# Start-up loads with batch-group-major input layouts, and a re-split of the last round's normalisation between the Scalar, Vector and GpSimd engines

A Trainium2 kernel in raw Bass, reviewed for correctness before it was run.

## The reference

~~~python
import numpy as np
import jax
import jax.numpy as jnp
def _softmax(x, axis=-1):
    return jax.nn.softmax(x, axis=axis)
def _gelu(x):
    return jax.nn.gelu(x, approximate=True)
def _silu(x):
    return jax.nn.silu(x)
def _sigmoid(x):
    return jax.nn.sigmoid(x)
def _layernorm(x, axis=-1, eps=1e-05):
    m = jnp.mean(x, axis=axis, keepdims=True)
    v = jnp.var(x, axis=axis, keepdims=True)
    return (x - m) / jnp.sqrt(v + eps)
def _scatter_add(tgt, idx, src, axis=0):
    return tgt.at[idx].add(src)
def _segment_sum(src, seg, n):
    return jax.ops.segment_sum(src, seg, n)
kernel_name = 'mk_adj_resnorm_d1_adj_r2_10e70f'
def setup_inputs(seed: int=0):
    np.random.seed(seed)
    _w = jnp.asarray
    def _rec_inputs():
        import jax
        import jax.numpy as jnp
        _gk = jax.random.key(seed)
        x = 7.22e-05 + 1 * jax.random.normal(jax.random.fold_in(_gk, 1), (64, 128, 256), jnp.float32)
        _a = jax.random.bernoulli(jax.random.fold_in(_gk, 2), 0.125, (128, 128))
        _a = jnp.logical_or(_a, jnp.swapaxes(_a, -1, -2))
        _a = jnp.logical_or(_a, jnp.eye(128, dtype=bool))
        _af = _a.astype(jnp.float32)
        _af = _af * jax.random.uniform(jax.random.fold_in(_gk, 3), (128, 128), jnp.float32, 0.05, 0.00390622)
        adj = _af
        return (x, adj)
    x, adj = _rec_inputs()
    def _L0_gnn_setup():
        import jax, jax.numpy as jnp
        import numpy as np
        B, N, D, T = (64, 128, 256, 3)
        def _lin(v, W, b):
            return jnp.einsum('...i,oi->...o', v, W) + b
        key = jax.random.key(seed)
        ks = jax.random.split(key, 12)
        s2 = 1.0 / np.sqrt(2 * D)
        s1 = 1.0 / np.sqrt(D)
        return {'x': jax.random.normal(ks[0], (B, N, D), jnp.float32), 'in_mat': jax.random.uniform(ks[1], (N, N), jnp.float32) / N, 'out_mat': jax.random.uniform(ks[2], (N, N), jnp.float32) / N, 'w3_w': jax.random.normal(ks[3], (D, 2 * D), jnp.float32) * s2, 'w3_b': jnp.zeros((D,), jnp.float32), 'u3_w': jax.random.normal(ks[4], (D, D), jnp.float32) * s1, 'u3_b': jnp.zeros((D,), jnp.float32), 'w4_w': jax.random.normal(ks[5], (D, 2 * D), jnp.float32) * s2, 'w4_b': jnp.zeros((D,), jnp.float32), 'w5_w': jax.random.normal(ks[6], (D, 2 * D), jnp.float32) * s2, 'w5_b': jnp.zeros((D,), jnp.float32), 'u5_w': jax.random.normal(ks[7], (D, D), jnp.float32) * s1, 'u5_b': jnp.zeros((D,), jnp.float32)}
    _L0_gnn_all = _L0_gnn_setup()
    _L0_gnn_in = {k: v for k, v in _L0_gnn_all.items() if k in ('w3_w', 'w3_b', 'u3_w', 'u3_b', 'w4_w', 'w4_b', 'w5_w', 'w5_b', 'u5_w', 'u5_b')}
    del _L0_gnn_all
    return {'x': x, 'adj': adj, 'L0_gnn_w3_w': _L0_gnn_in['w3_w'], 'L0_gnn_w3_b': _L0_gnn_in['w3_b'], 'L0_gnn_u3_w': _L0_gnn_in['u3_w'], 'L0_gnn_u3_b': _L0_gnn_in['u3_b'], 'L0_gnn_w4_w': _L0_gnn_in['w4_w'], 'L0_gnn_w4_b': _L0_gnn_in['w4_b'], 'L0_gnn_w5_w': _L0_gnn_in['w5_w'], 'L0_gnn_w5_b': _L0_gnn_in['w5_b'], 'L0_gnn_u5_w': _L0_gnn_in['u5_w'], 'L0_gnn_u5_b': _L0_gnn_in['u5_b']}
def reference(x, adj, L0_gnn_w3_w, L0_gnn_w3_b, L0_gnn_u3_w, L0_gnn_u3_b, L0_gnn_w4_w, L0_gnn_w4_b, L0_gnn_w5_w, L0_gnn_w5_b, L0_gnn_u5_w, L0_gnn_u5_b):
    import jax
    import jax.numpy as jnp
    def _L0_gnn_ref(x, in_mat, out_mat, w3_w, w3_b, u3_w, u3_b, w4_w, w4_b, w5_w, w5_b, u5_w, u5_b):
        import jax, jax.numpy as jnp
        import numpy as np
        B, N, D, T = (64, 128, 256, 3)
        def _lin(v, W, b):
            return jnp.einsum('...i,oi->...o', v, W) + b
        h = x
        for _ in range(T):
            a_in = jnp.einsum('nm,bmd->bnd', in_mat, h)
            a_out = jnp.einsum('nm,bmd->bnd', out_mat, h)
            av = jnp.concatenate([a_in, a_out], axis=-1)
            z = jax.nn.sigmoid(_lin(av, w3_w, w3_b) + _lin(h, u3_w, u3_b))
            r = jax.nn.sigmoid(_lin(av, w4_w, w4_b) + _lin(h, u3_w, u3_b))
            hv = jnp.tanh(_lin(av, w5_w, w5_b) + _lin(r * h, u5_w, u5_b))
            h = (1.0 - z) * h + z * hv
        return h
    x = _layernorm(x + _L0_gnn_ref(x, adj, adj, L0_gnn_w3_w, L0_gnn_w3_b, L0_gnn_u3_w, L0_gnn_u3_b, L0_gnn_w4_w, L0_gnn_w4_b, L0_gnn_w5_w, L0_gnn_w5_b, L0_gnn_u5_w, L0_gnn_u5_b), axis=-1)
    return x
_drawn_inputs = setup_inputs
def setup_inputs(seed=0):
    import zlib
    import numpy as np
    out = dict(_drawn_inputs(seed))
    spreads = {'L0_gnn_w3_b': (0.0, 0.442),
     'L0_gnn_u3_b': (0.0, 0.387),
     'L0_gnn_w4_b': (0.0, 0.8),
     'L0_gnn_w5_b': (0.0, 0.1),
     'L0_gnn_u5_b': (0.0, 0.1)}
    factors = {'L0_gnn_w4_w': 3.296}
    for name, (base, spread) in spreads.items():
        noise = np.random.default_rng([zlib.crc32(name.encode()), seed]).standard_normal(out[name].shape)
        drawn = base * np.exp(spread * noise) if base else spread * noise
        out[name] = jnp.asarray(drawn.astype(out[name].dtype))
    for name, factor in factors.items():
        out[name] = (out[name] * factor).astype(out[name].dtype)
    return out
~~~

## The kernel before

This version passed the check below.

Parts that the change does not touch are left out, as marked.

~~~python
from contextlib import ExitStack
import concourse.bass as bass
from concourse import mybir
F32 = mybir.dt.float32
F32R = mybir.dt.float32r
ALU = mybir.AluOpType
ACT = mybir.ActivationFunctionType
STEPS = 3
SLOTS = 4
P = 128
EPS = 1e-5
def build(nc, x_rows, x_nodes, x_cols, adj_t, w3_t, w4_t, w5_t, u3_t, u5_t, biases, out_rows):
    N, B, D = out_rows.shape
    ROWS = 512
    GB = ROWS // N
    C = D // P
    HB = GB // 2
    HALF = ROWS // 2
    FR = STEPS * SLOTS
    ROUNDS = B // (GB * SLOTS)
    BLK = 32
    QUADS = P // BLK
    LINE = C * GB * BLK
    WIDE = QUADS * LINE
    DMA = 16
    assert N == P and C == 2 and GB == 4 and ROUNDS * GB * SLOTS == B
    turned_h = [nc.dram_tensor(f"turned_h{k}", [P, QUADS, LINE], F32).ap() for k in range(2)]
    turned_a = nc.dram_tensor("turned_a", [P, QUADS, LINE], F32).ap()
    ctx = ExitStack()
    with ctx:
        def sb(name, shape, dt=F32):
            return ctx.enter_context(nc.sbuf_tensor(name, shape, dt))
        def ps(name):
            return ctx.enter_context(nc.psum_tensor(name, [P, 2, ROWS], F32))
        def sem(name):
            return ctx.enter_context(nc.semaphore(name))
# ... lines 37 to 48 left out
        BZ, BR, BV = range(3)
# ... lines 50 to 92 left out
            return t[:, :, :].rearrange("p c (b q s) -> p q (c b) s", q=QUADS, s=BLK)
        def by_batch(bank):
            return bank.rearrange("p (b d) -> p b d", b=HB)
        w_loaded = [sem(f"w_loaded{k}") for k in range(5)]
        adjT_loaded, bias_loaded = sem("adjT_loaded"), sem("bias_loaded")
        ident_zero, ident_ready, neg_half_ready = sem("ident_zero"), sem("ident_ready"), sem("neg_half_ready")
        wsum_ready, bias_ready = sem("wsum_ready"), sem("bias_ready")
        wt_hi_ready, wt_lo_ready = sem("wt_hi_ready"), sem("wt_lo_ready")
        x_loaded = [sem(f"x_loaded{k}") for k in range(2)]
        rows_first = [sem(f"rows_first{hf}") for hf in range(2)]
        stored = [sem(f"stored{k}") for k in range(2)]
        xT_loaded = [sem(f"xT_loaded{q}") for q in range(SLOTS)]
        xT_first = [sem(f"xT_first{c}") for c in range(C)]
        xh_ready = [sem(f"xh_ready{q}") for q in range(SLOTS)]
        moved = [sem(f"moved{q}") for q in range(SLOTS)]
        stats_ready = [sem(f"stats_ready{q}") for q in range(SLOTS)]
        meanvar_ready = [sem(f"meanvar_ready{q}") for q in range(SLOTS)]
        var_eps_ready = [sem(f"var_eps_ready{q}") for q in range(SLOTS)]
        neg_mean_ready = [sem(f"neg_mean_ready{q}") for q in range(SLOTS)]
# ... lines 112 to 132 left out
        rh_lo_ready = sem("rh_lo_ready")
        vpre_ready = sem("vpre_ready")
        v_ready = sem("v_ready")
        d_ready = sem("d_ready")
        zd_ready = sem("zd_ready")
        h_ready = sem("h_ready")
        tail_zpre, tail_z, tail_zd, tail_h = sem("tail_zpre"), sem("tail_z"), sem("tail_zd"), sem("tail_h")
        tail_d = sem("tail_d")
        tail_normed = [sem(f"tail_normed{b}") for b in range(GB)]
        tail_stored = sem("tail_stored")
        pool_passed, dve_passed = sem("pool_passed"), sem("dve_passed")
        def frames(i, j):
            return FR * i + (j + 1)
        def moves(i, j):
            return QUADS * DMA * (STEPS * i + j // SLOTS + 1)
        def parks(i, j):
            return DMA * (FR // 2 * i + j // 2 + 1)
        def turn(i, q):
            return SLOTS // 2 * i + (q // 2 + 1)
        def split_aggregates(i, j):
# ... lines 153 to 165 left out
        PREPARED = (U3, W4, W5, W3, U5)
        SUMMED = {W4: 1, W5: 2, W3: 4}
        def weight(k):
            return square[k - U3] if k in (U3, U5) else wsum[k]
        def y_bank(q, b):
            if q == SLOTS - 2:
                return by_batch(ps_a[:, b // HB, :])[:, b % HB, :]
            if b < HB:
                return ps_g[0][:, b, 0:D]
            return ps_v[:, b - HB, 0:D]
        block = ctx.enter_context(nc.Block())
        @block.sync
        def _(sp):
            def load_cols(i, q):
                sp.dma_start(xT[q][:, :, :], x_cols[:, bass.ds(SLOTS * i + q, 1), :, :]
                             .rearrange("p g c r -> p (g c) r")).then_inc(xT_loaded[q], DMA)
            def load_rows(i, q):
                sp.dma_start(flat(x_in[q % 2][:, :, :, :, :]),
                             x_rows[:, bass.ds(SLOTS * i + q, 1), :].rearrange("p g x -> p (g x)"))\
                  .then_inc(x_loaded[q % 2], DMA)
            def reload_rows(i, q):
                oi, oq = (i, q - 2) if q >= 2 else (i - 1, q + 2)
                sp.wait_ge(hn_lo_ready, split_aggregates(oi, oq))
                load_rows(i, q)
            def park_h(i, j):
                sp.wait_ge(hb_ready, frames(i, j))
                sp.dma_start(turned_h[j % 2], hb[j % 2][:, :, :]).then_inc(hb_parked[j % 2], DMA)
            def move_h(i, j):
                sp.wait_ge(hb_parked[j % 2], parks(i, j))
                for n in range(QUADS):
                    sp.dma_start(hn[j % SLOTS][n * BLK:(n + 1) * BLK, :, :, :, :].rearrange("r f c b i -> r f (c b i)"),
                                 turned_h[j % 2][:, n, :].rearrange("(f r) x -> r f x", f=QUADS))\
                      .then_inc(moved[j % SLOTS], DMA)
            def park_a(i, j):
                sp.wait_ge(ab_ready, split_aggregates(i, j))
                sp.dma_start(turned_a, ab[:, :, :]).then_inc(ab_parked, DMA)
            def move_a(i, j, first=False):
# ... lines 203 to 205 left out
                for f in range(QUADS):
                    sp.dma_start(aT[f * BLK:(f + 1) * BLK, :, :],
                                 turned_a[:, f, :].rearrange("(n r) x -> r n x", n=QUADS)).then_inc(a_moved, DMA)
            def store(i, q):
                sp.wait_ge(normed[q], GB * (i + 1))
                sp.dma_start(out_rows[:, bass.ds((SLOTS * i + q) * GB, GB), :],
                             y[q % 2][:, :, :]).then_inc(stored[q % 2], DMA)
            def frame(i, j, carry, refill, second=True):
                if refill and j == FR - 1:
# ... lines 215 to 228 left out
                    load_cols(bi + 1, bj % SLOTS)
                if refill and j in (4, 5):
                    reload_rows(i + 1, j - 4)
            for k in range(2):
                sp.sem_inc(stored[k], DMA)
            wide_in = [w3_t, w4_t, w5_t]
            def load_wide(k):
                sp.dma_start(wide[k][:, :, :, :], wide_in[k]).then_inc(w_loaded[k], DMA)
            sp.dma_start(adjT[:, :], adj_t).then_inc(adjT_loaded, DMA)
            for hf in range(2):
                part = slice(hf * HB, (hf + 1) * HB)
                sp.dma_start(x_first[0][:, part, :], x_nodes[:, part, :]).then_inc(rows_first[hf], DMA)
            for c in range(C):
                sp.dma_start(xT[0][:, c, :], x_cols[:, 0, c, :]).then_inc(xT_first[c], DMA)
            load_wide(W4)
            sp.dma_start(bias_in[:, :, :], biases).then_inc(bias_loaded, DMA)
            load_wide(W5)
            load_wide(W3)
            sp.dma_start(x_first[1][:, :, :], x_nodes[:, GB:2 * GB, :]).then_inc(rows_second, DMA)
            load_cols(0, 1)
            sp.dma_start(square[1][:, :, :], u5_t).then_inc(w_loaded[U5], DMA)
            load_rows(0, 2)
            load_cols(0, 2)
            load_rows(0, 3)
            load_cols(0, 3)
            park_a(0, 2)
            move_a(0, 2, first=True)
            EARLY = SLOTS
# ... lines 257 to 259 left out
                for j in range(EARLY, FR):
                    frame(i - 1, j, True, True)
                for j in range(EARLY):
                    frame(i, j, True, True)
            last = ROUNDS - 1
            for j in range(EARLY, FR - 1):
                frame(last, j, True, False, second=j + 2 < FR)
            for q in (0, 1, 2):
                store(last, q)
            for b in range(HB):
                sp.wait_ge(tail_normed[b], 1)
            sp.dma_start(out_rows[:, B - GB:B - GB + HB, :], y_tail[:, 0:HB, :]).then_inc(tail_stored, DMA)
            sp.wait_ge(tail_normed[GB - 1], 1)
            sp.dma_start(out_rows[:, B - 1:B, :], y_tail[:, GB - 1:GB, :]).then_inc(tail_stored, DMA)
            sp.wait_ge(stored[0], DMA * (SLOTS // 2 * ROUNDS + 1))
            sp.wait_ge(stored[1], DMA * (SLOTS // 2 * ROUNDS))
            sp.wait_ge(tail_stored, DMA * 3)
        @block.tensor
        def _(pe):
            def product(dst, lhs_hi, lhs_lo, rhs_hi, rhs_lo, first, last):
                nc.tensor.matmul(dst, lhs_lo, rhs_hi, start=first, stop=False, skip_group_check=True)
                nc.tensor.matmul(dst, lhs_hi, rhs_lo, start=False, stop=False, skip_group_check=True)
                return nc.tensor.matmul(dst, lhs_hi, rhs_hi, start=False, stop=last, skip_group_check=True)
            def dense(dst, k, oc, hi, lo, start, stop):
                for kc in range(C):
                    cols = slice(oc * P, (oc + 1) * P)
                    done = product(dst[:, oc, :], wt_hi[k][:, kc, cols], wt_lo[k][:, kc, cols],
                                   hi[:, kc, :], lo[:, kc, :], start and kc == 0, stop and kc == C - 1)
                return done
            def first_aggregate(j):
                if j == 1:
                    pe.wait_ge(rows_second, DMA)
                for hf in range(2):
                    if j == 0:
                        pe.wait_ge(rows_first[hf], DMA)
                    bank = by_chunk(ps_a[:, hf, :])
                    for bb in range(HB):
                        b = hf * HB + bb
                        for c in range(C):
                            done = nc.tensor.matmul(bank[:, c, bb * N:(bb + 1) * N],
                                                    x_first[j][:, b, c * P:(c + 1) * P],
                                                    adjT[:, :], start=True, stop=True)
                    done.then_inc(a_ready, 1)
            def aggregate(i, j, first=False):
# ... lines 304 to 347 left out
            def weight_ready(k):
                pe.wait_ge(wt_hi_ready, PREPARED.index(k) + 1)
                pe.wait_ge(wt_lo_ready, PREPARED.index(k) + 1)
            def part(dst, w, k, oc, kc, state, start, stop):
                return nc.tensor.matmul(dst[:, oc, :], w[k][:, kc, oc * P:(oc + 1) * P], state[:, kc, :],
                                        start=start, stop=stop, skip_group_check=True)
            def first_u():
                pe.wait_ge(wt_hi_ready, PREPARED.index(U3) + 1)
                for kc in range(C):
                    pe.wait_ge(hT_hi_ready, kc + 1)
                    for oc in range(C):
                        part(ps_g[0], wt_hi, U3, oc, kc, hT_hi, kc == 0, False)
                    pe.wait_ge(wt_lo_ready, PREPARED.index(U3) + 1)
                    for oc in range(C):
                        part(ps_g[0], wt_lo, U3, oc, kc, hT_hi, False, False)
# ... lines 363 to 366 left out
            def first_dense(dst, k, start, stop, done):
# ... lines 368 to 377 left out
                for oc in range(C):
                    for kc in range(C):
                        end = part(dst, wt_lo, k, oc, kc, aT_hi, False, stop and kc == C - 1)
                    if done:
                        end.then_inc(done, 1)
            def keep_warm(n):
                for _ in range(n):
                    nc.tensor.transpose(ps_g[0][:, 0, 0:P], ident[:, :], ident[:, :])
            def first_round():
                pe.wait_ge(ident_ready, 1)
                keep_warm(20)
                pe.wait_ge(adjT_loaded, DMA)
                first_aggregate(0)
                first_u()
                first_dense(ps_g[0], W4, False, True, rpre_ready)
                first_dense(ps_v, W5, True, False, None)
                pe.wait_ge(r_ready, C)
                first_dense(ps_g[0], W3, False, True, zpre_ready)
                first_aggregate(1)
                update_product(0, 1, False)
# ... lines 398 to 438 left out
            def last_output(c):
# ... lines 440 to 442 left out
                if c == C - 1:
                    done.then_inc(y_transposed, 1)
            def last_part(source, c, start):
                for b in range(HB, GB):
                    done = nc.tensor.matmul(y_bank(SLOTS - 1, b)[:, c * P:(c + 1) * P],
# ... lines 448 to 462 left out
                        pe.wait_ge(tail_z, oc + 1)
                    last_gate_z(oc, hf)
            pe.wait_ge(z_ready, C * frames(last, FR - 2))
            for c in range(C):
                pe.wait_ge(tail_h, c + 1)
                last_output(c)
                if c == 0:
                    pe.wait_ge(d_ready, C * frames(last, FR - 1))
                    pe.wait_ge(xh_ready[SLOTS - 1], last + 1)
                    for k in range(C):
                        last_part(xT[SLOTS - 1], k, True)
            for c in range(C):
                pe.wait_ge(tail_zd, C + c + 1)
                last_part(dz, c, False)
        @block.scalar
        def _(act):
            def first_a_high(j, hf):
                act.wait_ge(a_ready, 2 * frames(0, j) - 1 + hf)
                nc.scalar.copy(half(aT_hi, hf), by_chunk(ps_a[:, hf, :])).then_inc(a_hi_ready, 1)
            def a_high(i, j):
                act.wait_ge(a_moved, QUADS * DMA * split_aggregates(i, j))
                nc.scalar.copy(quads_first(aT_hi), by_block(aT)).then_inc(a_hi_ready, 2)
            def hn_high(i, j):
# ... lines 486 to 488 left out
                else:
                    act.wait_ge(moved[j % SLOTS], moves(i, j - SLOTS))
                    src = hn[j % SLOTS]
                nc.scalar.copy(hn_hi[:, :], flat(src[:, :, :, :, :])).then_inc(hn_hi_ready, 1)
            def h_high(i, j, c, first=False):
                if first:
                    act.wait_ge(xT_first[c], DMA)
                elif j < SLOTS:
                    act.wait_ge(xT_loaded[j], xT_loads(i, j))
                else:
                    act.wait_ge(h_ready, C * frames(i, j - SLOTS) - 1 + c)
                nc.scalar.copy(hT_hi[:, c, :], h_of(j)[:, c, :]).then_inc(hT_hi_ready, 1)
            def tanh_v(i, j):
                for oc in range(C):
                    act.wait_ge(vpre_ready, C * frames(i, j) - 1 + oc)
                    nc.scalar.activation(ps_v[:, oc, :], ps_v[:, oc, :], ACT.Tanh,
                                         bias=bias[:, BV, oc:oc + 1]).then_inc(v_ready, 1)
            def normalise(i, q):
                act.wait_ge(shift_ready[q], i + 1)
                act.wait_ge(stored[q % 2], DMA * turn(i, q))
                for b in range(GB):
                    nc.scalar.activation(y[q % 2][:, b, :].rearrange("p (c f i) -> p f c i", c=C, f=QUADS),
                                         hn[q][:, :, :, b, :], ACT.Identity, bias=shift[q][:, b:b + 1],
                                         scale=rstd[q][:, b:b + 1]).then_inc(normed[q], 1)
            def frame(i, j, carry, following, second, first=False):
                if carry or j > 0:
                    tanh_v(*frame_before(i, j))
                for oc in range(C):
# ... lines 517 to 519 left out
                    nc.scalar.activation(r_sb[:, oc, :], ps_g[j % 2][:, oc, :], ACT.Sigmoid,
                                         bias=bias[:, BR, oc:oc + 1]).then_inc(r_ready, 1)
                    if first and oc == 0:
                        weight_high(W3)
# ... lines 524 to 531 left out
                for oc in range(C):
# ... lines 533 to 535 left out
                    nc.scalar.activation(z[j % 2][:, oc, :], ps_g[j % 2][:, oc, :], ACT.Sigmoid,
                                         bias=bias[:, BZ, oc:oc + 1]).then_inc(z_ready, 1)
                if first:
                    weight_high(U5)
# ... lines 540 to 547 left out
                    normalise(i, 0)
                elif carry and j < SLOTS - 1:
                    normalise(i - 1, j + 1)
            def weight_high(k):
                if k in SUMMED:
                    act.wait_ge(wsum_ready, SUMMED[k])
                else:
                    act.wait_ge(w_loaded[k], DMA)
                nc.scalar.copy(wt_hi[k][:, :, :], weight(k)[:, :, :]).then_inc(wt_hi_ready, 1)
            act.dma_start(square[0][:, :, :], u3_t).then_inc(w_loaded[U3], DMA)
            act.wait_ge(neg_half_ready, 1)
            nc.scalar.activation(table_probe[:, :], neg_half[:, :], ACT.Sigmoid)
            weight_high(U3)
            for c in range(C):
                h_high(0, 0, c, first=True)
            for hf in range(2):
                first_a_high(0, hf)
            weight_high(W4)
            weight_high(W5)
# ... lines 567 to 577 left out
            j = FR - 1
            def scale(q, b):
                act.wait_ge(shift_ready[q], ROUNDS)
                if b == 0:
                    act.wait_ge(stored[q % 2], DMA * turn(last, q))
                if q == SLOTS - 2:
                    nc.scalar.activation(y[q % 2][:, b, :], y_bank(q, b), ACT.Identity, bias=shift[q][:, b:b + 1],
                                         scale=rstd[q][:, b:b + 1]).then_inc(normed[q], 1)
                else:
                    nc.scalar.activation(y[q % 2][:, b, :].rearrange("p (c f i) -> p f c i", c=C, f=QUADS),
                                         hn[q][:, :, :, b, :], ACT.Identity, bias=shift[q][:, b:b + 1],
                                         scale=rstd[q][:, b:b + 1]).then_inc(normed[q], 1)
            def last_tanh(frame_of, oc):
                act.wait_ge(vpre_ready, C * frames(last, frame_of) - 1 + oc)
                nc.scalar.activation(ps_v[:, oc, :], ps_v[:, oc, :], ACT.Tanh,
                                     bias=bias[:, BV, oc:oc + 1]).then_inc(v_ready, 1)
            tanh_v(last, j - 1)
            for oc in range(C):
                scale(0, oc)
                act.wait_ge(rpre_ready, C * frames(last, j) - 1 + oc)
                nc.scalar.activation(r_sb[:, oc, :], ps_g[1][:, oc, :], ACT.Sigmoid,
                                     bias=bias[:, BR, oc:oc + 1]).then_inc(r_ready, 1)
            scale(0, 2)
            for oc in range(C):
                act.wait_ge(rh_ready, C * frames(last, j) - 1 + oc)
                nc.scalar.copy(rh_hi[:, oc, :], rh[:, oc, :]).then_inc(rh_hi_ready, 1)
            scale(0, 3)
            last_tanh(j, 0)
            scale(1, 0)
            last_tanh(j, 1)
            for hf in range(2):
                for oc in range(C):
                    rows = slice(hf * HALF, (hf + 1) * HALF)
                    act.wait_ge(tail_zpre, C * hf + oc + 1)
                    nc.scalar.activation(z[1][:, oc, rows], ps_g[1][:, oc, rows], ACT.Sigmoid,
                                         bias=bias[:, BZ, oc:oc + 1]).then_inc(tail_z, 1)
            for b in range(1, GB):
                scale(1, b)
            scale(2, 0)
            scale(2, 1)
            q = SLOTS - 1
            def last_scale(b):
                act.wait_ge(shift_ready[q], last + 1 + b // HB)
                nc.scalar.activation(y_tail[:, b, :], y_bank(q, b), ACT.Identity, bias=shift[q][:, b:b + 1],
                                     scale=rstd[q][:, b:b + 1]).then_inc(tail_normed[b], 1)
            scale(2, 2)
            last_scale(0)
            scale(2, 3)
            last_scale(2)
            act.wait_ge(tail_normed[2], 1)
            act.dma_start(out_rows[:, B - 2:B - 1, :], y_tail[:, 2:3, :]).then_inc(tail_stored, DMA)
        @block.vector
        def _(dve):
            def statistics(i, q):
                dve.wait_ge(moved[q], moves(i, FR - SLOTS + q))
                for b in range(GB):
                    nc.vector.bn_stats(stats[q][:, b, :], hn[q][:, :, :, b, :]).then_inc(stats_ready[q], 1)
                dve.wait_ge(stats_ready[q], GB * (i + 1))
                dve.sem_inc(dve_passed, 1)
                for b in range(GB):
                    nc.vector.bn_aggr(meanvar[q][:, b, :], stats[q][:, b, :]).then_inc(meanvar_ready[q], 1)
            def transpose_blocks(i, j, again):
                dve.wait_ge(h_ready, C * frames(i, j))
                if again:
                    bi, bj = (i, j - 2) if j >= 2 else (i - 1, j - 2 + FR)
                    dve.wait_ge(moved[bj % SLOTS], moves(bi, bj))
                nc.vector.transpose(by_block(hb[j % 2]), quads_first(hT[j % SLOTS])).then_inc(hb_ready, 1)
            def transpose_a(i, j, first=False):
                dve.wait_ge(a_ready, 2 * frames(i, j))
                if not first:
                    dve.wait_ge(a_moved, QUADS * DMA * split_aggregates(*frame_before(i, j)))
                nc.vector.transpose(ab[:, :, :].rearrange("p q x -> p (q x)"),
                                    ps_a[:, :, :].rearrange("p k x -> p (k x)")).then_inc(ab_ready, 1)
            def first_a_low(j, hf):
                dve.wait_ge(a_hi_ready, 2 * frames(0, j) - 1 + hf)
                nc.vector.tensor_tensor(half(aT_lo, hf), by_chunk(ps_a[:, hf, :]), f32(half(aT_hi, hf)),
                                        ALU.subtract).then_inc(a_lo_ready, 1)
            def a_low(i, j):
                dve.wait_ge(a_hi_ready, 2 * frames(i, j))
                nc.vector.tensor_tensor(quads_first(aT_lo), by_block(aT), f32(quads_first(aT_hi)),
                                        ALU.subtract).then_inc(a_lo_ready, 2)
            def hn_low(i, j):
                dve.wait_ge(hn_hi_ready, split_aggregates(i, j))
                src = x_in[j % 2] if j < SLOTS else hn[j % SLOTS]
                nc.vector.tensor_tensor(hn_lo[:, :], flat(src[:, :, :, :, :]), f32(hn_hi[:, :]),
                                        ALU.subtract).then_inc(hn_lo_ready, 1)
            def add_x(i, j):
                q = j % SLOTS
# ... lines 666 to 668 left out
            def v_minus_h(i, j, c):
                dve.wait_ge(v_ready, C * frames(i, j) - 1 + c)
                nc.vector.tensor_tensor(dz[:, c, :], ps_v[:, c, :], h_of(j)[:, c, :],
                                        ALU.subtract).then_inc(d_ready, 1)
            def times_z(i, j, c):
                dve.wait_ge(d_ready, C * frames(i, j) - 1 + c)
                nc.vector.tensor_tensor(dz[:, c, :], dz[:, c, :], z[j % 2][:, c, :],
                                        ALU.mult).then_inc(zd_ready, 1)
            def new_h(i, j, c):
                dve.wait_ge(zd_ready, C * frames(i, j) - 1 + c)
# ... lines 679 to 684 left out
            def times_r(i, j, c):
                dve.wait_ge(r_ready, C * frames(i, j) - 1 + c)
                nc.vector.tensor_tensor(rh[:, c, :], r_sb[:, c, :], h_of(j)[:, c, :],
                                        ALU.mult).then_inc(rh_ready, 1)
            def rh_low(i, j, c):
                dve.wait_ge(rh_hi_ready, C * frames(i, j) - 1 + c)
# ... lines 691 to 748 left out
            def sum_halves(k):
                dve.wait_ge(w_loaded[k], DMA)
                nc.vector.tensor_tensor(wsum[k][:, :, :], wide[k][:, 0, :, :], wide[k][:, 1, :, :],
                                        ALU.add).then_inc(wsum_ready, 1)
            def subtract_r():
                dve.wait_ge(wsum_ready, SUMMED[W3] - 1)
                nc.vector.tensor_tensor(wsum[W3][:, :, :], wsum[W3][:, :, :], wsum[W4][:, :, :],
                                        ALU.subtract).then_inc(wsum_ready, 1)
            def weight_low(k):
                dve.wait_ge(wt_hi_ready, PREPARED.index(k) + 1)
                nc.vector.tensor_tensor(wt_lo[k][:, :, :], weight(k)[:, :, :], f32(wt_hi[k][:, :, :]),
                                        ALU.subtract).then_inc(wt_lo_ready, 1)
            weight_low(U3)
            for c in range(C):
# ... lines 763 to 791 left out
            new_h(last, j - 1, 1)
            def row_stats(q, b):
                nc.vector.bn_stats(stats[q][:, b, :], hn[q][:, :, :, b, :]).then_inc(stats_ready[q], 1)
            def last_aggr(q, batches):
                for b in batches:
                    nc.vector.bn_aggr(meanvar[q][:, b, :], stats[q][:, b, :]).then_inc(meanvar_ready[q], 1)
            def bank_stats(q, hf):
                dve.wait_ge(y_transposed, 2 * (q - (SLOTS - 2)) + hf + 1)
                for b in range(hf * HB, (hf + 1) * HB):
                    nc.vector.bn_stats(stats[q][:, b, :], y_bank(q, b)).then_inc(stats_ready[q], 1)
            def bank_aggr(q, hf):
                dve.wait_ge(stats_ready[q], GB * last + HB * (hf + 1))
                last_aggr(q, range(hf * HB, (hf + 1) * HB))
            times_r(last, j, 0)
            dve.wait_ge(moved[1], moves(last, FR - SLOTS + 1))
            row_stats(1, 0)
            row_stats(1, 1)
            times_r(last, j, 1)
            rh_low(last, j, 0)
            rh_low(last, j, 1)
            row_stats(1, 2)
            row_stats(1, 3)
            dve.wait_ge(stats_ready[1], GB * ROUNDS)
            last_aggr(1, range(GB))
            for hf in range(2):
                bank_stats(SLOTS - 2, hf)
            for hf in range(2):
                bank_aggr(SLOTS - 2, hf)
            def minus_h(c, rows, done):
                dve.wait_ge(v_ready, C * frames(last, j) - 1 + c)
                nc.vector.tensor_tensor(dz[:, c, rows], ps_v[:, c, rows], hT[SLOTS - 1][:, c, rows],
                                        ALU.subtract).then_inc(done, 1)
            def last_times_z(c, hf):
                rows = slice(hf * HALF, (hf + 1) * HALF)
                dve.wait_ge(tail_z, C * hf + c + 1)
                nc.vector.tensor_tensor(dz[:, c, rows], dz[:, c, rows], z[1][:, c, rows], ALU.mult).then_inc(tail_zd, 1)
            def add_base(c):
                rows = slice(0, HALF)
                dve.wait_ge(tail_zd, c + 1)
                dve.wait_ge(xh_ready[SLOTS - 1], last + 1)
                nc.vector.tensor_tensor(hT[SLOTS - 1][:, c, rows], dz[:, c, rows], xT[SLOTS - 1][:, c, rows],
                                        ALU.add).then_inc(tail_h, 1)
            minus_h(0, slice(0, ROWS), d_ready)
            minus_h(1, slice(0, HALF), tail_d)
            dve.wait_ge(d_ready, C * frames(last, j) - 1)
            last_times_z(0, 0)
            minus_h(1, slice(HALF, ROWS), d_ready)
            add_base(0)
            dve.wait_ge(tail_d, 1)
            last_times_z(1, 0)
            add_base(1)
            last_times_z(0, 1)
            dve.wait_ge(d_ready, C * frames(last, j))
            last_times_z(1, 1)
            q = SLOTS - 1
            for hf in range(2):
                part = slice(hf * HB, (hf + 1) * HB)
                bank_stats(q, hf)
                bank_aggr(q, hf)
                dve.wait_ge(meanvar_ready[q], GB * last + HB * (hf + 1))
                nc.vector.tensor_scalar(var_eps[q][:, part], meanvar[q][:, part, 1], EPS, None,
                                        ALU.add).then_inc(var_eps_ready[q], 1)
            for b in (1, 3):
                dve.wait_ge(rstd_ready[q], last + 1 + b // HB)
                nc.vector.tensor_scalar(y_tail[:, b, :], y_bank(q, b), meanvar[q][:, b, 0:1], rstd[q][:, b:b + 1],
                                        ALU.subtract, ALU.mult).then_inc(tail_normed[b], 1)
        @block.gpsimd
        def _(pool):
            def scale_and_shift(i, q, part=slice(0, GB), nth=1, in_loop=True):
                pool.wait_ge(meanvar_ready[q], GB * i + part.stop)
                if in_loop:
                    pool.sem_inc(pool_passed, 1)
                nc.gpsimd.tensor_scalar(var_eps[q][:, part], meanvar[q][:, part, 1], EPS, None,
                                        ALU.add).then_inc(var_eps_ready[q], 1)
                nc.gpsimd.tensor_scalar(neg_mean[q][:, part], meanvar[q][:, part, 0], -1.0, None,
                                        ALU.mult).then_inc(neg_mean_ready[q], 1)
                pool.wait_ge(var_eps_ready[q], i + nth)
                nc.gpsimd.tensor_tensor(rstd[q][:, part], var_eps[q][:, part], neg_half[:, part],
                                        ALU.pow).then_inc(rstd_ready[q], 1)
                pool.wait_ge(rstd_ready[q], i + nth)
                pool.wait_ge(neg_mean_ready[q], i + nth)
                nc.gpsimd.tensor_tensor(shift[q][:, part], neg_mean[q][:, part], rstd[q][:, part],
                                        ALU.mult).then_inc(shift_ready[q], 1)
            nc.gpsimd.memset(ident[:, :], 0.0).then_inc(ident_zero, 1)
            pool.wait_ge(ident_zero, 1)
            nc.gpsimd.affine_select(out=ident[:, :], in_=ident[:, :], compare_op=ALU.not_equal, fill=1.0,
                                    base=0, pattern=[[-1, P]], channel_multiplier=1).then_inc(ident_ready, 1)
            nc.gpsimd.memset(neg_half[:, :], -0.5).then_inc(neg_half_ready, 1)
            pool.wait_ge(neg_half_ready, 1)
            with pool.Fori(1, ROUNDS) as i:
                for q in range(SLOTS):
                    scale_and_shift(i - 1, q)
            last = ROUNDS - 1
            for q in (0, 1, 2):
                scale_and_shift(last, q, in_loop=False)
            q = SLOTS - 1
            for hf in range(2):
                part = slice(hf * HB, (hf + 1) * HB)
                pool.wait_ge(var_eps_ready[q], last + hf + 1)
                nc.gpsimd.tensor_tensor(rstd[q][:, part], var_eps[q][:, part], neg_half[:, part],
                                        ALU.pow).then_inc(rstd_ready[q], 1)
                nc.gpsimd.tensor_scalar(neg_mean[q][:, part], meanvar[q][:, part, 0], -1.0, None,
                                        ALU.mult).then_inc(neg_mean_ready[q], 1)
                pool.wait_ge(rstd_ready[q], last + hf + 1)
                pool.wait_ge(neg_mean_ready[q], last + hf + 1)
                nc.gpsimd.tensor_tensor(shift[q][:, part], neg_mean[q][:, part], rstd[q][:, part],
                                        ALU.mult).then_inc(shift_ready[q], 1)
def kernel(**inputs):
    import numpy as np
    import concourse.bacc as bacc
    from concourse.bass_utils import run_bass_kernel_spmd
    x, adj = np.asarray(inputs["x"]), np.asarray(inputs["adj"])
    B, N, D = x.shape
    C, GB, QUADS, BLK = D // P, 4, 4, 32
    def w(name):
        return np.asarray(inputs[f"L0_gnn_{name}_w"])
    def features_first(a, parts):
        return a.T.reshape(parts, C, P, D).transpose(2, 0, 1, 3)
    bias_names = ("w3", "u3", "w4", "w5", "u5")
    laid = {
        "x_rows": x.reshape(B // GB, GB, N, C, QUADS, BLK).transpose(2, 0, 4, 3, 1, 5).reshape(N, B // GB, GB * D),
        "x_nodes": x[0:2 * GB].transpose(1, 0, 2),
        "x_cols": x.reshape(B // GB, GB * N, C, P).transpose(3, 0, 2, 1),
        "adj_t": adj.T,
        "w3_t": features_first(w("w3"), 2),
        "w4_t": features_first(w("w4"), 2),
        "w5_t": features_first(w("w5"), 2),
        "u3_t": features_first(w("u3"), 1)[:, 0],
        "u5_t": features_first(w("u5"), 1)[:, 0],
        "biases": np.stack([np.asarray(inputs[f"L0_gnn_{k}_b"]).reshape(C, P) for k in bias_names]).transpose(2, 0, 1),
    }
    nc = bacc.Bacc("TRN2", target_bir_lowering=False, num_devices=1)
    arrays, args = {}, []
    for name, a in laid.items():
        a = np.ascontiguousarray(a)
        arrays[f"in_{name}"] = a
        args.append(nc.dram_tensor(f"in_{name}", a.shape, mybir.dt.from_np(a.dtype), kind="ExternalInput").ap())
    args.append(nc.dram_tensor("out", (N, B, D), F32, kind="ExternalOutput").ap())
# ... lines 930 to 933 left out
~~~

## The change

The change shortens both ends of the kernel. At the start, the host lays `x_rows`, `x_nodes` and `x_cols` out group by group so that each load of a whole group reads one contiguous block. The first node tile arrives in one DMA on the Scalar queue, while the U3 weights move to the Sync queue. In the last round, slot 1 is normalised earlier, the Vector engine takes batch 0 of slot 2, and slot 3 is centred and then scaled so that centring need not wait for the reciprocal deviation. The final stores become two half-group DMAs.

~~~diff
--- before.py
+++ after.py
@@ -98,9 +98,9 @@
         ident_zero, ident_ready, neg_half_ready = sem("ident_zero"), sem("ident_ready"), sem("neg_half_ready")
         wsum_ready, bias_ready = sem("wsum_ready"), sem("bias_ready")
         wt_hi_ready, wt_lo_ready = sem("wt_hi_ready"), sem("wt_lo_ready")
         x_loaded = [sem(f"x_loaded{k}") for k in range(2)]
-        rows_first = [sem(f"rows_first{hf}") for hf in range(2)]
+        rows_first = sem("rows_first")
         stored = [sem(f"stored{k}") for k in range(2)]
         xT_loaded = [sem(f"xT_loaded{q}") for q in range(SLOTS)]
         xT_first = [sem(f"xT_first{c}") for c in range(C)]
         xh_ready = [sem(f"xh_ready{q}") for q in range(SLOTS)]
@@ -138,8 +138,9 @@
         h_ready = sem("h_ready")
         tail_zpre, tail_z, tail_zd, tail_h = sem("tail_zpre"), sem("tail_z"), sem("tail_zd"), sem("tail_h")
         tail_d = sem("tail_d")
         tail_normed = [sem(f"tail_normed{b}") for b in range(GB)]
+        tail_centred = [sem(f"tail_centred{hf}") for hf in range(2)]
         tail_stored = sem("tail_stored")
         pool_passed, dve_passed = sem("pool_passed"), sem("dve_passed")
         def frames(i, j):
             return FR * i + (j + 1)
@@ -176,13 +177,13 @@
         block = ctx.enter_context(nc.Block())
         @block.sync
         def _(sp):
             def load_cols(i, q):
-                sp.dma_start(xT[q][:, :, :], x_cols[:, bass.ds(SLOTS * i + q, 1), :, :]
-                             .rearrange("p g c r -> p (g c) r")).then_inc(xT_loaded[q], DMA)
+                sp.dma_start(xT[q][:, :, :], x_cols[bass.ds(SLOTS * i + q, 1), :, :, :]
+                             .rearrange("g p c r -> p (g c) r")).then_inc(xT_loaded[q], DMA)
             def load_rows(i, q):
                 sp.dma_start(flat(x_in[q % 2][:, :, :, :, :]),
-                             x_rows[:, bass.ds(SLOTS * i + q, 1), :].rearrange("p g x -> p (g x)"))\
+                             x_rows[bass.ds(SLOTS * i + q, 1), :, :].rearrange("g p x -> p (g x)"))\
                   .then_inc(x_loaded[q % 2], DMA)
             def reload_rows(i, q):
                 oi, oq = (i, q - 2) if q >= 2 else (i - 1, q + 2)
                 sp.wait_ge(hn_lo_ready, split_aggregates(oi, oq))
@@ -234,18 +235,16 @@
             wide_in = [w3_t, w4_t, w5_t]
             def load_wide(k):
                 sp.dma_start(wide[k][:, :, :, :], wide_in[k]).then_inc(w_loaded[k], DMA)
             sp.dma_start(adjT[:, :], adj_t).then_inc(adjT_loaded, DMA)
-            for hf in range(2):
-                part = slice(hf * HB, (hf + 1) * HB)
-                sp.dma_start(x_first[0][:, part, :], x_nodes[:, part, :]).then_inc(rows_first[hf], DMA)
+            sp.dma_start(square[0][:, :, :], u3_t).then_inc(w_loaded[U3], DMA)
             for c in range(C):
-                sp.dma_start(xT[0][:, c, :], x_cols[:, 0, c, :]).then_inc(xT_first[c], DMA)
+                sp.dma_start(xT[0][:, c, :], x_cols[0, :, c, :]).then_inc(xT_first[c], DMA)
             load_wide(W4)
             sp.dma_start(bias_in[:, :, :], biases).then_inc(bias_loaded, DMA)
             load_wide(W5)
             load_wide(W3)
-            sp.dma_start(x_first[1][:, :, :], x_nodes[:, GB:2 * GB, :]).then_inc(rows_second, DMA)
+            sp.dma_start(x_first[1][:, :, :], x_nodes[1]).then_inc(rows_second, DMA)
             load_cols(0, 1)
             sp.dma_start(square[1][:, :, :], u5_t).then_inc(w_loaded[U5], DMA)
             load_rows(0, 2)
             load_cols(0, 2)
@@ -265,16 +264,16 @@
             for j in range(EARLY, FR - 1):
                 frame(last, j, True, False, second=j + 2 < FR)
             for q in (0, 1, 2):
                 store(last, q)
-            for b in range(HB):
-                sp.wait_ge(tail_normed[b], 1)
-            sp.dma_start(out_rows[:, B - GB:B - GB + HB, :], y_tail[:, 0:HB, :]).then_inc(tail_stored, DMA)
-            sp.wait_ge(tail_normed[GB - 1], 1)
-            sp.dma_start(out_rows[:, B - 1:B, :], y_tail[:, GB - 1:GB, :]).then_inc(tail_stored, DMA)
+            for hf in range(2):
+                for b in range(hf * HB, (hf + 1) * HB):
+                    sp.wait_ge(tail_normed[b], 1)
+                sp.dma_start(out_rows[:, B - GB + hf * HB:B - GB + (hf + 1) * HB, :],
+                             y_tail[:, hf * HB:(hf + 1) * HB, :]).then_inc(tail_stored, DMA)
             sp.wait_ge(stored[0], DMA * (SLOTS // 2 * ROUNDS + 1))
             sp.wait_ge(stored[1], DMA * (SLOTS // 2 * ROUNDS))
-            sp.wait_ge(tail_stored, DMA * 3)
+            sp.wait_ge(tail_stored, DMA * 2)
         @block.tensor
         def _(pe):
             def product(dst, lhs_hi, lhs_lo, rhs_hi, rhs_lo, first, last):
                 nc.tensor.matmul(dst, lhs_lo, rhs_hi, start=first, stop=False, skip_group_check=True)
@@ -286,13 +285,10 @@
                     done = product(dst[:, oc, :], wt_hi[k][:, kc, cols], wt_lo[k][:, kc, cols],
                                    hi[:, kc, :], lo[:, kc, :], start and kc == 0, stop and kc == C - 1)
                 return done
             def first_aggregate(j):
-                if j == 1:
-                    pe.wait_ge(rows_second, DMA)
+                pe.wait_ge(rows_second if j == 1 else rows_first, DMA)
                 for hf in range(2):
-                    if j == 0:
-                        pe.wait_ge(rows_first[hf], DMA)
                     bank = by_chunk(ps_a[:, hf, :])
                     for bb in range(HB):
                         b = hf * HB + bb
                         for c in range(C):
@@ -384,9 +380,9 @@
                 for _ in range(n):
                     nc.tensor.transpose(ps_g[0][:, 0, 0:P], ident[:, :], ident[:, :])
             def first_round():
                 pe.wait_ge(ident_ready, 1)
-                keep_warm(20)
+                keep_warm(14)
                 pe.wait_ge(adjT_loaded, DMA)
                 first_aggregate(0)
                 first_u()
                 first_dense(ps_g[0], W4, False, True, rpre_ready)
@@ -468,10 +464,9 @@
                 last_output(c)
                 if c == 0:
                     pe.wait_ge(d_ready, C * frames(last, FR - 1))
                     pe.wait_ge(xh_ready[SLOTS - 1], last + 1)
-                    for k in range(C):
-                        last_part(xT[SLOTS - 1], k, True)
+                last_part(xT[SLOTS - 1], c, True)
             for c in range(C):
                 pe.wait_ge(tail_zd, C + c + 1)
                 last_part(dz, c, False)
         @block.scalar
@@ -553,9 +548,9 @@
                     act.wait_ge(wsum_ready, SUMMED[k])
                 else:
                     act.wait_ge(w_loaded[k], DMA)
                 nc.scalar.copy(wt_hi[k][:, :, :], weight(k)[:, :, :]).then_inc(wt_hi_ready, 1)
-            act.dma_start(square[0][:, :, :], u3_t).then_inc(w_loaded[U3], DMA)
+            act.dma_start(x_first[0][:, :, :], x_nodes[0]).then_inc(rows_first, DMA)
             act.wait_ge(neg_half_ready, 1)
             nc.scalar.activation(table_probe[:, :], neg_half[:, :], ACT.Sigmoid)
             weight_high(U3)
             for c in range(C):
@@ -601,32 +596,34 @@
             for oc in range(C):
                 act.wait_ge(rh_ready, C * frames(last, j) - 1 + oc)
                 nc.scalar.copy(rh_hi[:, oc, :], rh[:, oc, :]).then_inc(rh_hi_ready, 1)
             scale(0, 3)
+            for b in range(GB):
+                scale(1, b)
             last_tanh(j, 0)
-            scale(1, 0)
             last_tanh(j, 1)
             for hf in range(2):
                 for oc in range(C):
                     rows = slice(hf * HALF, (hf + 1) * HALF)
                     act.wait_ge(tail_zpre, C * hf + oc + 1)
                     nc.scalar.activation(z[1][:, oc, rows], ps_g[1][:, oc, rows], ACT.Sigmoid,
                                          bias=bias[:, BZ, oc:oc + 1]).then_inc(tail_z, 1)
             for b in range(1, GB):
-                scale(1, b)
-            scale(2, 0)
-            scale(2, 1)
+                scale(2, b)
             q = SLOTS - 1
-            def last_scale(b):
-                act.wait_ge(shift_ready[q], last + 1 + b // HB)
-                nc.scalar.activation(y_tail[:, b, :], y_bank(q, b), ACT.Identity, bias=shift[q][:, b:b + 1],
+            def centre(b):
+                act.wait_ge(neg_mean_ready[q], last + 1 + b // HB)
+                nc.scalar.activation(y_tail[:, b, :], y_bank(q, b), ACT.Identity,
+                                     bias=neg_mean[q][:, b:b + 1]).then_inc(tail_centred[b // HB], 1)
+            def scale_centred(b):
+                act.wait_ge(rstd_ready[q], last + 1 + b // HB)
+                act.wait_ge(tail_centred[b // HB], 1)
+                nc.scalar.activation(y_tail[:, b, :], y_tail[:, b, :], ACT.Identity,
                                      scale=rstd[q][:, b:b + 1]).then_inc(tail_normed[b], 1)
-            scale(2, 2)
-            last_scale(0)
-            scale(2, 3)
-            last_scale(2)
-            act.wait_ge(tail_normed[2], 1)
-            act.dma_start(out_rows[:, B - 2:B - 1, :], y_tail[:, 2:3, :]).then_inc(tail_stored, DMA)
+            centre(0)
+            scale_centred(0)
+            centre(2)
+            scale_centred(2)
         @block.vector
         def _(dve):
             def statistics(i, q):
                 dve.wait_ge(moved[q], moves(i, FR - SLOTS + q))
@@ -801,19 +798,18 @@
                     nc.vector.bn_stats(stats[q][:, b, :], y_bank(q, b)).then_inc(stats_ready[q], 1)
             def bank_aggr(q, hf):
                 dve.wait_ge(stats_ready[q], GB * last + HB * (hf + 1))
                 last_aggr(q, range(hf * HB, (hf + 1) * HB))
+            dve.wait_ge(moved[1], moves(last, FR - SLOTS + 1))
+            for b in range(GB - 1):
+                row_stats(1, b)
             times_r(last, j, 0)
-            dve.wait_ge(moved[1], moves(last, FR - SLOTS + 1))
-            row_stats(1, 0)
-            row_stats(1, 1)
+            row_stats(1, GB - 1)
+            dve.wait_ge(stats_ready[1], GB * ROUNDS)
+            last_aggr(1, range(GB))
             times_r(last, j, 1)
             rh_low(last, j, 0)
             rh_low(last, j, 1)
-            row_stats(1, 2)
-            row_stats(1, 3)
-            dve.wait_ge(stats_ready[1], GB * ROUNDS)
-            last_aggr(1, range(GB))
             for hf in range(2):
                 bank_stats(SLOTS - 2, hf)
             for hf in range(2):
                 bank_aggr(SLOTS - 2, hf)
@@ -831,8 +827,13 @@
                 dve.wait_ge(xh_ready[SLOTS - 1], last + 1)
                 nc.vector.tensor_tensor(hT[SLOTS - 1][:, c, rows], dz[:, c, rows], xT[SLOTS - 1][:, c, rows],
                                         ALU.add).then_inc(tail_h, 1)
             minus_h(0, slice(0, ROWS), d_ready)
+            q = SLOTS - 2
+            dve.wait_ge(rstd_ready[q], ROUNDS)
+            dve.wait_ge(stored[0], DMA * turn(last, q))
+            nc.vector.tensor_scalar(y[0][:, 0, :], y_bank(q, 0), meanvar[q][:, 0, 0:1], rstd[q][:, 0:1],
+                                    ALU.subtract, ALU.mult).then_inc(normed[q], 1)
             minus_h(1, slice(0, HALF), tail_d)
             dve.wait_ge(d_ready, C * frames(last, j) - 1)
             last_times_z(0, 0)
             minus_h(1, slice(HALF, ROWS), d_ready)
@@ -886,17 +887,14 @@
                 scale_and_shift(last, q, in_loop=False)
             q = SLOTS - 1
             for hf in range(2):
                 part = slice(hf * HB, (hf + 1) * HB)
+                pool.wait_ge(meanvar_ready[q], GB * last + HB * (hf + 1))
+                nc.gpsimd.tensor_scalar(neg_mean[q][:, part], meanvar[q][:, part, 0], -1.0, None,
+                                        ALU.mult).then_inc(neg_mean_ready[q], 1)
                 pool.wait_ge(var_eps_ready[q], last + hf + 1)
                 nc.gpsimd.tensor_tensor(rstd[q][:, part], var_eps[q][:, part], neg_half[:, part],
                                         ALU.pow).then_inc(rstd_ready[q], 1)
-                nc.gpsimd.tensor_scalar(neg_mean[q][:, part], meanvar[q][:, part, 0], -1.0, None,
-                                        ALU.mult).then_inc(neg_mean_ready[q], 1)
-                pool.wait_ge(rstd_ready[q], last + hf + 1)
-                pool.wait_ge(neg_mean_ready[q], last + hf + 1)
-                nc.gpsimd.tensor_tensor(shift[q][:, part], neg_mean[q][:, part], rstd[q][:, part],
-                                        ALU.mult).then_inc(shift_ready[q], 1)
 def kernel(**inputs):
     import numpy as np
     import concourse.bacc as bacc
     from concourse.bass_utils import run_bass_kernel_spmd
@@ -908,11 +906,11 @@
     def features_first(a, parts):
         return a.T.reshape(parts, C, P, D).transpose(2, 0, 1, 3)
     bias_names = ("w3", "u3", "w4", "w5", "u5")
     laid = {
-        "x_rows": x.reshape(B // GB, GB, N, C, QUADS, BLK).transpose(2, 0, 4, 3, 1, 5).reshape(N, B // GB, GB * D),
-        "x_nodes": x[0:2 * GB].transpose(1, 0, 2),
-        "x_cols": x.reshape(B // GB, GB * N, C, P).transpose(3, 0, 2, 1),
+        "x_rows": x.reshape(B // GB, GB, N, C, QUADS, BLK).transpose(0, 2, 4, 3, 1, 5).reshape(B // GB, N, GB * D),
+        "x_nodes": x[0:2 * GB].reshape(2, GB, N, D).transpose(0, 2, 1, 3),
+        "x_cols": x.reshape(B // GB, GB * N, C, P).transpose(0, 3, 2, 1),
         "adj_t": adj.T,
         "w3_t": features_first(w("w3"), 2),
         "w4_t": features_first(w("w4"), 2),
         "w5_t": features_first(w("w5"), 2),
~~~

## The check

The check is the build for the chip, then a run in the instruction-level simulator with its race detector on. The run must end, and the outputs must be finite and agree with the reference within bounds. The ways it can end:

A. it passes
B. a data race: two accesses to the same memory (SBUF, PSUM or DRAM) that nothing orders, a PSUM bank conflict among them
C. a semaphore race: a wait that different increments can meet, or an increment or clear that is not ordered with a wait and can change what the wait sees
D. deadlock or hang: instructions wait on each other for ever, whether the build finds the cycle, the simulator stops, or the run times out
E. NaN or inf turns up in an output or on the way
F. wrong values: finite, but they differ from the reference by more than the check allows
G. a read of memory that was never written or still holds another tile's data, or an access out of bounds
H. the build refuses the kernel: no space, an operand or instruction that the hardware rules do not allow, or a check of the builder such as low-precision accumulation
I. the chip stops the program with an error

## The review, before the run

The tail deserves the most attention, because work on shared buffers moves between engines there. ROUNDS = 64 / 16 = 4, so `last` = 3.

**`y[0]` in the last round (least trusted).** `y[q % 2]` serves slots 0 and 2. `store(last, 0)` reads all of `y[0]` by DMA and then raises `stored[0]`. Counting the initial `sp.sem_inc`, that brings `stored[0]` to 16 · (1 + 6 + 1) = 128. This equals `DMA * turn(last, 2)` = 16 · 8.

Slot 2 then overwrites `y[0]`, so every writer needs that wait. In `scale`, the wait is guarded by `if b == 0:`. Previously ACT ran `scale(2, 0)` first, so its in-order queue covered batches 1 to 3.

Now ACT runs only `for b in range(1, GB): scale(2, b)`. Batch 0 moves to DVE, and the wait goes with it: `dve.wait_ge(stored[0], DMA * turn(last, q))`. ACT's highest remaining wait on `stored[0]` is `turn(last, 0)` = 7, or 112, which only covers `store(last - 1, 2)`.

Indirect ordering does not appear to close the gap:
- `shift_ready[2]` comes from Pool, which waits for `meanvar_ready[2]`. DVE raises that in `bank_aggr`, before its `stored[0]` wait.
- The sigmoids before it wait on `tail_zpre`. The visible part of PE's z-gate code waits on `tail_z`, which is ACT's own semaphore.
- DVE's later signals (`d_ready`, `tail_h`, `tail_zd`) reach PE only after the z gates.

So ACT's writes to `y[0][:, 1:4, :]` are unordered with the DMA that reads slot 0's result. In time, the slot 1 scaling and the tanh work may hide the overlap, but no semaphore orders the two.

**`ps_a` bank 0.** `y_bank(2, 0)` and `y_bank(2, 1)` are the two halves of `ps_a[:, 0, :]`, one 2 KiB bank. DVE's new `tensor_scalar` reads the first half while ACT's `scale(2, 1)` reads the second. Both need only Pool's statistics (`rstd_ready[2]`, `shift_ready[2]`), and neither waits for the other. The Trainium skill's PSUM page counts a ScalarE read against a VectorE read of one bank and quadrant as a collision, even on disjoint columns. This is a second unordered pair.

**Checked and found safe**
- `normed[2]`: one DVE and three ACT increments take it from 12 to 16. `store(last, 2)` waits for 16, so it needs all four in any order.
- `rstd_ready[2]` reaches 4 = ROUNDS. It also covers the `meanvar` that DVE reads.
- Slot 1: `scale(1, 0)` still runs on ACT and takes the `stored[1]` wait. `last_aggr(1)` precedes `times_r(last, j, 1)`, so `shift_ready[1]` can arrive before `last_tanh`, with no cycle.
- Moving the `moved[1]` wait ahead of `times_r` needs only frame 9's move, which does not depend on frame 11's `rh`.
- Slot 3: `neg_mean_ready[3]` and `rstd_ready[3]` go 3, 4, 5 against waits of `last + 1 + b // HB`. `tail_centred` orders the in-place scaling.
- Slot 3 banks: ACT reads bank 0 of `ps_g[0]` and `ps_v`, and DVE reads bank 1 of each.
- `tail_stored`: two DMAs give 32, as awaited. All four `tail_normed` are waited on.
- PE: `last_output` writes `ps_g[0]` and `last_part` writes `ps_v`. Interleaving them leaves the order of the starts in each `ps_v` bank unchanged.
- `rows_first`: one DMA of 16, one wait of 16, covering the whole tile.
- Layouts: `x_nodes[0]` is [N, GB, D] and `x_cols[0, :, c, :]` is [P, 512]. Both match their destinations.
- `(g c)` and `(g x)` now merge a size-1 dimension with a non-adjacent stride. That should be accepted, with a small build risk.
- Numerics: `(y - mean) * rstd` is the same formula in two steps.

Chances: A 6%, B 85%, C 2%, D 1%, E 0.5%, F 1%, G 0.5%, H 3.5%, I 0.5%.

Forecast: B

## The result

The version failed with a data race.

~~~text
PsumBankConflict: PSUM bank conflict (core 0): Activation READ(ps_a) and the earlier DVE READ(ps_a) both use PSUM bank 2, partitions 0-31, and nothing orders them: the earlier instruction is DVE instruction #909 and engine Activation is only synchronized with DVE instructions through #907. Two engines may not access one 2048-byte PSUM bank within the same 32-partition quadrant at the same time, reads included and whether or not their bytes overlap (here partitions 0-127 on DVE and 0-127 on Activation): the bank is one single-ported RAM per partition and the hardware does not arbitrate. On trn2 the NEFF runs to completion and NRT reports TRAINIUM_NC_ERROR_TYPE_PSUM_COLLISION (NRT_EXEC_COMPLETED_WITH_ERR, code 1004), a colliding read can return corrupted data and a colliding Activation or DVE write is mostly dropped; measured for every pairing of a PE write, an Activation read or write and a DVE read or write in one block, clean across quadrants and across banks. Order the two with a semaphore wait, or put them on different banks. (neuron-cc's scheduler fences such pairs, in a pass concourse does not run; Tile serializes the accesses to each PSUM bank.)
Prior Instruction I-4627 : DVE TensorScalarPtr wait:S[stored0]>=128 out=[dt.float32@y0_set:[[1024, 128], [1, 256]]] in=[dt.float32@ps_a_set:[[1024, 128], [1, 256]], dt.float32@meanvar2_set:[[8, 128], [1, 1]], dt.float32@rstd2_set:[[4, 128], [1, 1]]] op0=AluOpType.subtract reverse0=False op1=AluOpType.mult reverse1=False apply_transpose=False is_tensor_scalar_addr=False is_scalar_tensor_tensor=False is_tensor_tensor_scan=False negate_second_output=False  update:S[normed2]++1
Current Instruction I-3535 : ACT Activation wait:S[shift_ready2]>=4 out=[dt.float32@y0_set+256:[[1024, 128], [1, 256]]] in=[dt.float32@ps_a_set+256:[[1024, 128], [1, 256]], dt.float32@shift2_set+1:[[4, 128], [1, 1]], dt.float32@rstd2_set+1:[[4, 128], [1, 1]], 0] func=ActivationFunctionType.Identity  update:S[normed2]++1
~~~

## The repair

A later version passed the same check. Against the failing version:

~~~diff
--- before.py
+++ after.py
@@ -601,18 +601,19 @@
                 scale(1, b)
             last_tanh(j, 0)
             last_tanh(j, 1)
             for hf in range(2):
                 for oc in range(C):
                     rows = slice(hf * HALF, (hf + 1) * HALF)
                     act.wait_ge(tail_zpre, C * hf + oc + 1)
                     nc.scalar.activation(z[1][:, oc, rows], ps_g[1][:, oc, rows], ACT.Sigmoid,
                                          bias=bias[:, BZ, oc:oc + 1]).then_inc(tail_z, 1)
+            act.wait_ge(normed[2], GB * last + 1)
             for b in range(1, GB):
                 scale(2, b)
             q = SLOTS - 1
             def centre(b):
                 act.wait_ge(neg_mean_ready[q], last + 1 + b // HB)
                 nc.scalar.activation(y_tail[:, b, :], y_bank(q, b), ACT.Identity,
                                      bias=neg_mean[q][:, b:b + 1]).then_inc(tail_centred[b // HB], 1)
             def scale_centred(b):
                 act.wait_ge(rstd_ready[q], last + 1 + b // HB)
~~~

## Why

**The fault.** The change splits slot 2's last-round normalisation between two engines. ACT's loop becomes `for b in range(1, GB):` with `scale(2, b)`. DVE takes batch 0 with a new `nc.vector.tensor_scalar(y[0][:, 0, :], y_bank(q, 0), ...)`, where `q = SLOTS - 2`.

For that slot, `y_bank` returns `by_batch(ps_a[:, b // HB, :])[:, b % HB, :]`. With `HB` = 2, batches 0 and 1 both lie in `ps_a[:, 0, :]`. Batch 0 takes fp32 columns 0 to 255 and batch 1 takes columns 256 to 511 of one 2048-byte bank. The tool prints exactly this: DVE reads `ps_a_set`, ACT reads `ps_a_set+256`, both in PSUM bank 2 over partitions 0-127. Batches 2 and 3 use `ps_a[:, 1, :]`, so of ACT's three calls only `scale(2, 1)` shares a bank with the new DVE read.

**Why nothing orders the pair.** `scale(2, 1)` waits for `shift_ready[2]` to reach `ROUNDS` = 4, which is the printed `S[shift_ready2]>=4`. Pool raises it in `scale_and_shift(last, 2)`, after `meanvar_ready[2]` reaches 16. DVE raises `meanvar_ready[2]` in `bank_aggr`, and its code reaches `bank_aggr` before `minus_h(0, ...)` and the new `tensor_scalar`. That chain therefore orders ACT only behind earlier DVE work.

The tool agrees. The DVE read is instruction #909, and Activation is synchronised only through #907. DVE's own waits, `rstd_ready[2]` and `stored[0]` at 16 · `turn(3, 2)` = 128, do not wait for ACT's batch 1 read either.

Before the change, ACT read all four batches of slot 2. DVE's only reads of those halves at this point were in `bank_stats`, which lies ahead of `shift_ready[2]` on the same chain.

**The repair.** It adds one line ahead of the loop: `act.wait_ge(normed[2], GB * last + 1)`, a wait for 13. The three earlier rounds give `normed[2]` 3 · 4 = 12. In the last round ACT's three increments stand after this wait in ACT's queue, so only DVE's `tensor_scalar` can supply the thirteenth. That increment comes when the `tensor_scalar` completes, so the DVE read is over before ACT touches the bank.

This is a cure, because a real completion now orders the pair. It adds no cycle that the printed code shows. DVE's `tensor_scalar` needs `v_ready` from `last_tanh(j, 0)`, `normed[0]` from `scale(0, ...)` by way of `store(last, 0)`, and Pool's `rstd_ready[2]`. All the ACT work in that list stands earlier in ACT's code. The repaired version passed the check.

The same line also orders ACT's writes to `y[0][:, 1:4, :]` behind `store(last, 0)`. DVE raises `normed[2]` only after waiting for `stored[0]` at 128, the wait that ACT lost when batch 0 left its loop. The repair has no other line. The new layouts, the weight queue swap and the slot 3 centring are unchanged and are not involved.

**Not settled.** The run stopped at the bank conflict. It does not show whether the `y[0]` writes would also have been reported, since left-out PE or ACT lines could have ordered them. It also does not show which DVE instruction is #907.

## On a chip

It would do harm if the two reads overlapped in time: the Trainium skill's page "PSUM — Partial Sum Buffer" measures ScalarE reads against VectorE reads of one bank and quadrant as raising `PSUM_COLLISION`, even on disjoint columns, with colliding readers mostly getting wrong data, and the tool message gives status 1004 and says that a colliding read can return corrupted data. Whether these two reads would meet on a chip is a matter of timing that nothing shown measures.

## The review in hindsight

The forecast of B was right, and the reported pair is named in the review. The step that found it was mapping `y_bank(2, 0)` and `y_bank(2, 1)` to "the two halves of `ps_a[:, 0, :]`, one 2 KiB bank", and then finding that "Both need only Pool's statistics (`rstd_ready[2]`, `shift_ready[2]`), and neither waits for the other." The tool's two instructions are that pair.

The run does not settle the ranking. The review gave "least trusted" to the `y[0]` overwrite and put the bank pair second. The `y[0]` argument depends on no left-out line ordering ACT behind `store(last, 0)`, and the review itself hedged it with "does not appear to close the gap". The tool named the bank pair, and the run stopped there without settling the `y[0]` one. Both suspicions lead to the same letter, and the repair's single wait orders both.

## What to carry to other kernels

When part of a loop over PSUM slices moves to another engine, map every slice to its bank and quadrant. ScalarE and VectorE reads of one bank in the same quadrant need an order even when both only read and their columns are disjoint. A shared upstream semaphore does not order two consumers against each other, so one must wait, directly or through other waits, on the other's completion, or the two must use different banks or different quadrants. Where a guard such as `if b == 0:` holds a wait, check whether the iterations left behind still have that wait from somewhere.
